# A change to a kernel

A Trainium2 kernel in Tile for eight cores. Each change is traced through the code before it is run; then its result is given, and at the end why.

## The inputs

From the reference program:

~~~python
kernel_name = 'mk_adj_resnorm_d4_adj_r2_861291'
~~~

The reference program's inputs, by name, type and shape, before any split over the cores:

~~~text
x: bfloat16 [8, 1024, 128]
adj: bfloat16 [8, 1024, 1024]
L0_gnn_weight: bfloat16 [256, 128]
L0_gnn_bias: bfloat16 [128]
L1_gnn_w_se: bfloat16 [3, 128]
L1_gnn_b_se: bfloat16 [3]
L1_gnn_conv1_w: bfloat16 [128, 128, 1]
L1_gnn_bn1_g: bfloat16 [128]
L1_gnn_bn1_b: bfloat16 [128]
L1_gnn_bn1_m: bfloat16 [128]
L1_gnn_bn1_v: bfloat16 [128]
L1_gnn_conv2_w: bfloat16 [128, 128, 17]
L1_gnn_bn2_g: bfloat16 [128]
L1_gnn_bn2_b: bfloat16 [128]
L1_gnn_bn2_m: bfloat16 [128]
L1_gnn_bn2_v: bfloat16 [128]
L1_gnn_w_msg: bfloat16 [128, 128]
L1_gnn_b_msg: bfloat16 [128]
L1_gnn_w_ih: bfloat16 [384, 256]
L1_gnn_b_ih: bfloat16 [384]
L1_gnn_w_hh: bfloat16 [384, 128]
L1_gnn_b_hh: bfloat16 [384]
L2_gnn_W_proj: bfloat16 [128, 128]
L2_gnn_a_w: bfloat16 [1, 65]
L2_gnn_bias: bfloat16 [128]
L3_gnn_W: bfloat16 [128, 128]
L3_gnn_conv_w: bfloat16 [4]
L3_gnn_conv_b: bfloat16 [1]
~~~

## The kernel

This version passes the check below. Lines that stand in the diff are not repeated here, as marked.

~~~python
import concourse.tile as tile
from concourse import bass, mybir
from concourse.masks import make_identity
F32 = mybir.dt.float32
BF = mybir.dt.bfloat16
ALU = mybir.AluOpType
ACT = mybir.ActivationFunctionType
LN_EPS = 1e-5
T = 8
P = 128
N = 1024
def input_shard_spec():
    graph = ("core_a", "core_b", "hbm")
    return {"x": (graph, None, None), "adj": (graph, None, None)}
def kernel(tc: tile.TileContext, ins: dict, outs: list) -> None:
    nc = tc.nc
    with (
        tc.sbuf_pool(name="sb", bufs=1) as sb,
        tc.sbuf_pool(name="wk", bufs=3) as wk,
        tc.psum_pool(name="pbig", bufs=3) as pbig,
        tc.psum_pool(name="pacc", bufs=2) as pacc,
        nc.allow_non_contiguous_dma(reason="small weight vectors"),
    ):
        build(nc, tc, ins, outs, sb, wk, pbig, pacc)
# ... lines 25 to 64 stand in the diff
    nc.sync.dma_start(out=wmsg[:], in_=ins["L1_gnn_w_msg"])
    wih = sb.tile([P, 3, 256], BF, name="wih")
    nc.sync.dma_start(out=wih[:], in_=ins["L1_gnn_w_ih"].rearrange("(a p) k -> p a k", p=P))
    whh = sb.tile([P, 3, P], BF, name="whh")
    nc.sync.dma_start(out=whh[:], in_=ins["L1_gnn_w_hh"].rearrange("(a p) k -> p a k", p=P))
    wproj = sb.tile([P, P], BF, name="wproj")
# ... lines 71 to 159 stand in the diff
        [whh[:, a, :] for a in range(3)] + [wproj[:], w3[:]]
    for i, s_ in enumerate(srcs):
        PE.transpose(pb[:, blk(i)], s_, ident[:])
    wT = sb.tile([P, 13, P], BF, name="wT")
# ... lines 164 to 201 stand in the diff
    V.tensor_scalar(out=sel[:, 0:18].rearrange("p (a b) -> p a b", b=3), in0=i3.broadcast_to([3, 6, 3]),
                    scalar1=-2.0, scalar2=None, op0=ALU.mult)
    for c, n in ((32, 6), (64, 3), (105, 3)):
        V.tensor_copy(out=sel[:, c:c + 3 * n].rearrange("p (a b) -> p a b", b=3), in_=i3.broadcast_to([3, n, 3]))
    crow = sb.tile([1, 3, P], BF, name="crow")
    G.memset(crow[:], 0.0)
    for k, c, n in ((0, 6, 6), (0, 15, 3), (0, 35, 3), (0, 41, 6), (0, 67, 6), (0, 108, 6),
                    (1, 15, 3), (1, 44, 3), (1, 70, 3), (1, 111, 3)):
        G.memset(crow[:, k, c:c + n], -1.0)
    G.memset(crow[:, 2, 73:82], 1.0)
# ... lines 212 to 219 stand in the diff
    V.tensor_copy(out=wrep[:], in_=ps[:, 128:256])
    perm = sb.tile([P, P], BF, name="perm")
# ... lines 222 to 415 stand in the diff
~~~

## The check

Each version is built for the chip and then run in the instruction-level simulator with its race detector on. The run must end, and the outputs must be finite and agree with the reference within bounds. A version can fail by a data race, a semaphore race, a deadlock, NaN or inf, wrong values, a read of memory that it has not written, or a refusal by the build. The simulator fills memory that was never written with NaN and refuses most reads of bytes that still belong to an earlier tile. Tile gives a tile its slot at its first write; tiles of one tag take their slots in the order in which the code first writes them, while other ready work may be reordered; a deadlock over slots is found when the kernel is built.

## Change 1, to the kernel above

~~~diff
--- before.py
+++ after.py
@@ -25,40 +25,53 @@
 def build(nc, tc, ins, outs, sb, wk, pbig, pacc):
     ins = {k: v[:] for k, v in ins.items()}
     V, S, G, PE = nc.vector, nc.scalar, nc.gpsimd, nc.tensor
+    order = {mybir.EngineType.PE, mybir.EngineType.Activation, mybir.EngineType.DVE, mybir.EngineType.Pool,
+             mybir.EngineType.SP}
+    mine = sb.tile([P, T, P], BF, name="mine")
+    with tc.manual_schedule(engines=order):
+        compute(nc, tc, ins, sb, wk, pbig, pacc, mine)
+    every = sb.tile([P, 8, T, P], BF, name="every")
+    with tc.collective(replica_groups=[list(range(8))], shared_outs=[every[:]], sems=1) as cc:
+        (recv,) = cc.sems
+        cc.remote_dma_broadcast_einops(every[:], mine[:], remote_sem=recv, repeat="R p t f -> S p R t f")
+        cc.wait_inc(recv, 16, acquire=[every[:]])
+    for r in range(8):
+        nc.sync.dma_start(out=outs[0][r].rearrange("(p t) d -> p t d", t=T), in_=every[:, r])
+def compute(nc, tc, ins, sb, wk, pbig, pacc, mine):
+    V, S, G, PE = nc.vector, nc.scalar, nc.gpsimd, nc.tensor
     def big():
         return pbig.tile([P, 1024], F32, name="big")
     def acc():
         return pacc.tile([P, 512], F32, name="acc")
     def blk(i):
         return slice(i * P, (i + 1) * P)
+    def half(k):
+        return slice(512 * k, 512 * k + 512)
+    def mm(o, l, r, start=True, stop=True):
+        PE.matmul(o, l, r, start=start, stop=stop, skip_group_check=not start)
+    ident = sb.tile([P, P], BF, name="ident")
+    make_identity(nc, ident[:])
     xs = sb.tile([P, T, P], BF, name="xs")
     adj = [sb.tile([P, N], BF, name=f"adj{t}") for t in range(T)]
-    nc.scalar.dma_start(out=xs[:], in_=ins["x"][0].rearrange("(t p) d -> p t d", p=P))
+    adjv = ins["adj"][0].rearrange("(p t) m -> t p m", t=T)
     w0 = sb.tile([P, 2, P], BF, name="w0")
+    nc.scalar.dma_start(out=xs[:], in_=ins["x"][0].rearrange("(p t) d -> p t d", t=T))
     nc.scalar.dma_start(out=w0[:], in_=ins["L0_gnn_weight"].rearrange("(a p) f -> p a f", p=P))
     for t in range(T):
-        nc.sync.dma_start(out=adj[t][:], in_=ins["adj"][0, t * P:(t + 1) * P, :])
-    vrows = sb.tile([8, P], BF, name="vrows")
-    for i, nm in enumerate(["bn1_g", "bn2_g", "bn1_v", "bn2_v", "bn1_m", "bn2_m", "bn1_b", "bn2_b"]):
-        nc.gpsimd.dma_start(out=vrows[i:i + 1, :], in_=ins["L1_gnn_" + nm].unsqueeze(0))
-    b0 = sb.tile([P, 2, 129], BF, name="b0")
+        nc.sync.dma_start(out=adj[t][:], in_=adjv[t])
+    b0 = sb.tile([P, 129], BF, name="b0")
     G.memset(b0[:], 0.0)
-    for j in range(2):
-        nc.scalar.dma_start(out=b0[0:1, j, 0:P], in_=ins["L0_gnn_bias"].unsqueeze(0))
-    bg = sb.tile([P, 512], BF, name="bg")
-    G.memset(bg[:], 0.0)
-    nc.scalar.dma_start(out=bg[0:1, 0:384], in_=ins["L1_gnn_b_ih"].unsqueeze(0))
-    nc.scalar.dma_start(out=bg[1:2, 0:256], in_=ins["L1_gnn_b_hh"][0:256].unsqueeze(0))
-    nc.scalar.dma_start(out=bg[1:2, 384:512], in_=ins["L1_gnn_b_hh"][256:384].unsqueeze(0))
-    bm = sb.tile([P, P], BF, name="bm")
-    G.memset(bm[:], 0.0)
-    nc.scalar.dma_start(out=bm[0:1, :], in_=ins["L1_gnn_b_msg"].unsqueeze(0))
+    nc.gpsimd.dma_start(out=b0[0:1, 0:P], in_=ins["L0_gnn_bias"].unsqueeze(0))
     ones = sb.tile([P, P], BF, name="ones")
     G.memset(ones[:], 1.0)
+    mhalf = sb.tile([P, T], F32, name="mhalf")
+    G.memset(mhalf[:], -0.5)
+    xw = sb.tile([P, T, 129], BF, name="xw")
+    G.memset(xw[:, :, 128:129], 1.0)
+    conv2 = sb.tile([P, P, 17], BF, name="conv2")
+    nc.sync.dma_start(out=conv2[:], in_=ins["L1_gnn_conv2_w"])
     conv1 = sb.tile([P, P], BF, name="conv1")
     nc.sync.dma_start(out=conv1[:], in_=ins["L1_gnn_conv1_w"].rearrange("o i k -> o (i k)"))
-    conv2 = sb.tile([P, P, 17], BF, name="conv2")
-    nc.sync.dma_start(out=conv2[:], in_=ins["L1_gnn_conv2_w"])
     wse = sb.tile([3, P], BF, name="wse")
     nc.sync.dma_start(out=wse[:], in_=ins["L1_gnn_w_se"])
     wmsg = sb.tile([P, P], BF, name="wmsg")
@@ -71,89 +84,109 @@
     nc.sync.dma_start(out=wproj[:], in_=ins["L2_gnn_W_proj"])
     w3 = sb.tile([P, P], BF, name="w3")
     nc.sync.dma_start(out=w3[:], in_=ins["L3_gnn_W"])
+    vrows = sb.tile([8, P], BF, name="vrows")
+    for i, nm in enumerate(["bn1_g", "bn2_g", "bn1_v", "bn2_v", "bn1_m", "bn2_m", "bn1_b", "bn2_b"]):
+        nc.gpsimd.dma_start(out=vrows[i:i + 1, :], in_=ins["L1_gnn_" + nm].unsqueeze(0))
     awc = sb.tile([P, 3], BF, name="awc")
     aw = ins["L2_gnn_a_w"]
+    nc.gpsimd.dma_start(out=awc[:, 2:3], in_=aw[0:1, 64:65].to_broadcast([P, 1]))
     for h in range(4):
         nc.gpsimd.dma_start(out=awc[32 * h:32 * h + 32, 0:2], in_=aw[0, 0:64].rearrange("(k d) -> d k", d=32))
-    nc.gpsimd.dma_start(out=awc[:, 2:3], in_=aw[0:1, 64:65].to_broadcast([P, 1]))
+    bm = sb.tile([P, P], BF, name="bm")
+    G.memset(bm[:], 0.0)
+    nc.gpsimd.dma_start(out=bm[0:1, :], in_=ins["L1_gnn_b_msg"].unsqueeze(0))
+    bg = sb.tile([P, 512], BF, name="bg")
+    G.memset(bg[:], 0.0)
+    nc.gpsimd.dma_start(out=bg[0:1, 0:384], in_=ins["L1_gnn_b_ih"].unsqueeze(0))
+    nc.gpsimd.dma_start(out=bg[1:2, 0:256], in_=ins["L1_gnn_b_hh"][0:256].unsqueeze(0))
+    nc.gpsimd.dma_start(out=bg[1:2, 384:512], in_=ins["L1_gnn_b_hh"][256:384].unsqueeze(0))
     cw = sb.tile([P, 5], BF, name="cw")
     nc.gpsimd.dma_start(out=cw[:, 0:4], in_=ins["L3_gnn_conv_w"].unsqueeze(0).to_broadcast([P, 4]))
     nc.gpsimd.dma_start(out=cw[:, 4:5], in_=ins["L3_gnn_conv_b"].unsqueeze(0).to_broadcast([P, 1]))
     b2 = sb.tile([P, P], BF, name="b2")
     nc.gpsimd.dma_start(out=b2[:], in_=ins["L2_gnn_bias"].unsqueeze(0).to_broadcast([P, P]))
-    ident = sb.tile([P, P], BF, name="ident")
-    make_identity(nc, ident[:])
-    mhalf = sb.tile([P, T], F32, name="mhalf")
-    G.memset(mhalf[:], -0.5)
-    wcol = sb.tile([P, 2], F32, name="wcol")
-    V.tensor_copy(out=wcol[:, 0:1], in_=awc[:, 2:3])
-    V.tensor_scalar(out=wcol[:, 1:2], in0=awc[:, 2:3], scalar1=0.2, scalar2=None, op0=ALU.mult)
-    cwf = sb.tile([P, 5], F32, name="cwf")
-    V.tensor_copy(out=cwf[:], in_=cw[:])
-    def rstd(dst, var_ap, eps, n):
-        tmp = wk.tile([P, n], F32, name=f"rs{n}")
-        V.tensor_scalar(out=tmp[:], in0=var_ap, scalar1=eps, scalar2=None, op0=ALU.add)
-        G.tensor_tensor(out=dst, in0=tmp[:], in1=mhalf[:, 0:n], op=ALU.pow)
+    def ln_tail(y, outs_, eps, st):
+        k = len(outs_)
+        mv = wk.tile([P, k, 2], F32, name=f"mv{k}")
+        rs = wk.tile([P, k], F32, name=f"rs{k}")
+        nb = wk.tile([P, k], F32, name=f"nb{k}")
+        for i in range(k):
+            V.bn_aggr(out=mv[:, i, :], in_=st[:, i])
+        G.tensor_scalar(out=rs[:], in0=mv[:, :, 1], scalar1=1.0, scalar2=eps, op0=ALU.mult, op1=ALU.add)
+        G.tensor_tensor(out=rs[:], in0=rs[:], in1=mhalf[:, 0:k], op=ALU.pow)
+        G.tensor_tensor(out=nb[:], in0=mv[:, :, 0], in1=rs[:], op=ALU.mult)
+        G.tensor_scalar(out=nb[:], in0=nb[:], scalar1=-1.0, scalar2=0.0, op0=ALU.mult, op1=ALU.add)
+        for i in range(k):
+            G.tensor_scalar(out=outs_[i], in0=y[:, i, :], scalar1=rs[:, i:i + 1], scalar2=nb[:, i:i + 1],
+                            op0=ALU.mult, op1=ALU.add)
     def layernorm(y, outs_, eps):
         k = len(outs_)
         st = wk.tile([P, k, 6], F32, name=f"st{k}")
-        mv = wk.tile([P, k, 2], F32, name=f"mv{k}")
-        rs = wk.tile([P, k], F32, name=f"rsd{k}")
         for i in range(k):
             V.bn_stats(out=st[:, i, :], in_=y[:, i, :])
-            V.bn_aggr(out=mv[:, i, :], in_=st[:, i, :])
-        rstd(rs[:], mv[:, :, 1], eps, k)
-        for i in range(k):
-            V.tensor_scalar(out=outs_[i], in0=y[:, i, :], scalar1=mv[:, i, 0:1], scalar2=rs[:, i:i + 1],
-                            op0=ALU.subtract, op1=ALU.mult)
-    def transpose_blocks(src, dst):
-        ps = big()
-        pb = ps[:].bitcast(BF)
-        for t in range(T):
-            PE.transpose(pb[:, blk(t)], src[:, t, :], ident[:])
-        V.tensor_copy(out=dst[:, 0:512], in_=pb[:, 0:512])
-        S.copy(out=dst[:, 512:1024], in_=pb[:, 512:1024])
+        ln_tail(y, outs_, eps, st)
     xT = sb.tile([P, N], BF, name="xT")
-    transpose_blocks(xs, xT)
-    xw = sb.tile([P, T, 129], BF, name="xw")
-    G.memset(xw[:, :, 128:129], 1.0)
-    ps = big()
+    ps = big()
+    pb = ps[:].bitcast(BF)
     for t in range(T):
-        PE.matmul(ps[:, blk(t)], xT[:, blk(t)], w0[:, 1, :], start=True, stop=True)
-    V.tensor_copy(out=xw[:, 0:4, 0:P], in_=ps[:, 0:512].rearrange("p (t f) -> p t f", f=P))
-    S.copy(out=xw[:, 4:8, 0:P], in_=ps[:, 512:1024].rearrange("p (t f) -> p t f", f=P))
+        PE.transpose(pb[:, blk(t)], xs[:, t, :], ident[:])
+    V.tensor_copy(out=xT[:, half(0)], in_=pb[:, half(0)])
+    S.copy(out=xT[:, half(1)], in_=pb[:, half(1)])
+    ps = big()
+    for t in range(T):
+        mm(ps[:, blk(t)], xT[:, blk(t)], w0[:, 1, :])
+    V.tensor_copy(out=xw[:, 0:4, 0:P], in_=ps[:, half(0)].rearrange("p (t f) -> p t f", f=P))
+    S.copy(out=xw[:, 4:8, 0:P], in_=ps[:, half(1)].rearrange("p (t f) -> p t f", f=P))
     AT = sb.tile([P, T, N], BF, name="AT")
     x1 = sb.tile([P, T, P], BF, name="x1")
     rinv = sb.tile([P, T], F32, name="rinv")
-    E1 = [sb.tile([P, N], BF, name=f"E1_{t}") for t in range(T)]
-    csum = sb.tile([P, T], F32, name="csum")
-    for tp in range(T // 2):
-        ps = big()
-        pb = ps[:].bitcast(BF).rearrange("p (t m n) -> p t m n", t=2, m=T)
-        for k in range(2):
-            t = 2 * tp + k
-            for m in range(T):
-                PE.transpose(pb[:, k, m, :], adj[t][:, blk(m)], ident[:])
-            if k == 0:
-                V.tensor_copy(out=AT[:, :, blk(t)], in_=pb[:, k])
-            else:
-                S.copy(out=AT[:, :, blk(t)], in_=pb[:, k])
-        a = acc()
-        PE.matmul(a[:, 0:258], ones[:], b0[:].rearrange("p a b -> p (a b)"), start=True, stop=True)
-        for k in range(2):
-            t = 2 * tp + k
-            PE.matmul(a[:, 129 * k:129 * k + 128], xT[:, blk(t)], w0[:, 0, :], start=False, stop=True,
-                      skip_group_check=True)
-            for m in range(T):
-                PE.matmul(a[:, 129 * k:129 * k + 129], AT[:, m, blk(t)], xw[:, m, :], start=False,
-                          stop=(m == T - 1), skip_group_check=True)
-        av = a[:, 0:258].rearrange("p (k f) -> p k f", k=2)
+    def a_trans(t):
+        ps = acc()
+        pb = ps[:].bitcast(BF).rearrange("p (m n) -> p m n", m=T)
+        src = adj[t][:].rearrange("p (q m) -> p m q", m=T)
+        for m in range(T):
+            PE.transpose(pb[:, m, :], src[:, m, :], ident[:])
+        (V.tensor_copy if t % 2 == 0 else S.copy)(out=AT[:, :, blk(t)], in_=pb)
+    l0 = {}
+    def l0_mm(t):
+        tp, k = divmod(t, 2)
+        if k == 0:
+            l0[tp] = big()
+        o = l0[tp][:, 512 * k:512 * k + 129]
+        mm(o, ones[:], b0[:])
+        PE.matmul(o[:, 0:P], xT[:, blk(t)], w0[:, 0, :], start=False, stop=True, skip_group_check=True)
+        for m in range(T):
+            mm(o, AT[:, m, blk(t)], xw[:, m, :], start=False)
+    def l0_ew(tp):
+        av = l0[tp][:].rearrange("p (k f) -> p k f", k=2)
         y = wk.tile([P, 2, P], F32, name="y")
         V.scalar_tensor_tensor(out=y[:], in0=av[:, :, 0:P], scalar=0.0, in1=xs[:, 2 * tp:2 * tp + 2, :],
                                op0=ALU.max, op1=ALU.add)
         V.tensor_scalar(out=rinv[:, 2 * tp:2 * tp + 2], in0=av[:, :, P], scalar1=1e-9, scalar2=None, op0=ALU.add)
         layernorm(y, [x1[:, 2 * tp, :], x1[:, 2 * tp + 1, :]], LN_EPS)
+    for t in range(T):
+        a_trans(t)
+        if t >= 1:
+            l0_mm(t - 1)
+        if t >= 2 and t % 2 == 0:
+            l0_ew(t // 2 - 1)
+    l0_mm(T - 1)
+    l0_ew(3)
     V.reciprocal(out=rinv[:], in_=rinv[:])
+    ps = acc()
+    pb = ps[:].bitcast(BF)
+    PE.transpose(pb[:, 0:8], vrows[:], ident[0:8, 0:8])
+    bnc = sb.tile([P, 8], F32, name="bnc")
+    V.tensor_copy(out=bnc[:], in_=pb[:, 0:8])
+    bsc = sb.tile([P, 2], F32, name="bsc")
+    bsh = sb.tile([P, 2], F32, name="bsh")
+    G.tensor_scalar(out=bsc[:], in0=bnc[:, 2:4], scalar1=1.0, scalar2=1e-5, op0=ALU.mult, op1=ALU.add)
+    G.tensor_tensor(out=bsc[:], in0=bsc[:], in1=mhalf[:, 0:2], op=ALU.pow)
+    G.tensor_tensor(out=bsc[:], in0=bsc[:], in1=bnc[:, 0:2], op=ALU.mult)
+    G.tensor_tensor(out=bsh[:], in0=bsc[:], in1=bnc[:, 4:6], op=ALU.mult)
+    G.tensor_tensor(out=bsh[:], in0=bnc[:, 6:8], in1=bsh[:], op=ALU.subtract)
+    c2s = sb.tile([P, P, 17], BF, name="c2s")
+    G.tensor_scalar(out=c2s[:], in0=conv2[:], scalar1=bsc[:, 1:2], scalar2=1.0, op0=ALU.mult, op1=ALU.mult)
     ps = big()
     pb = ps[:].bitcast(BF)
     srcs = [conv1[:], wmsg[:]] + [wih[:, a, 128 * k:128 * k + 128] for k in range(2) for a in range(3)] + \
@@ -164,38 +197,6 @@
     V.tensor_copy(out=wT[:], in_=pb[:, 0:13 * P].rearrange("p (a f) -> p a f", f=P))
     wcv1, wmsT, wi0, wi1, wh, w3T = (wT[:, 0, :], wT[:, 1, :], wT[:, 2:5, :], wT[:, 5:8, :], wT[:, 8:11, :],
                                      wT[:, 12, :])
-    ps = acc()
-    pb = ps[:].bitcast(BF)
-    PE.transpose(pb[:, 0:8], vrows[:], ident[0:8, 0:8])
-    bnc = sb.tile([P, 8], F32, name="bnc")
-    V.tensor_copy(out=bnc[:], in_=pb[:, 0:8])
-    bsc = sb.tile([P, 2], F32, name="bsc")
-    rstd(bsc[:], bnc[:, 2:4], 1e-5, 2)
-    V.tensor_tensor(out=bsc[:], in0=bsc[:], in1=bnc[:, 0:2], op=ALU.mult)
-    bsh = sb.tile([P, 2], F32, name="bsh")
-    V.tensor_tensor(out=bsh[:], in0=bsc[:], in1=bnc[:, 4:6], op=ALU.mult)
-    V.tensor_tensor(out=bsh[:], in0=bnc[:, 6:8], in1=bsh[:], op=ALU.subtract)
-    c2s = sb.tile([P, P, 17], BF, name="c2s")
-    V.tensor_scalar(out=c2s[:], in0=conv2[:], scalar1=bsc[:, 1:2], scalar2=None, op0=ALU.mult)
-    c2T = sb.tile([P, 17, P], BF, name="c2T")
-    for lo, hi in ((0, 8), (8, 16), (16, 17)):
-        ps = big()
-        pb = ps[:].bitcast(BF)
-        for k in range(lo, hi):
-            PE.transpose(pb[:, blk(k - lo)], c2s[:, :, k], ident[:])
-        eng = V.tensor_copy if lo != 8 else S.copy
-        eng(out=c2T[:, lo:hi, :], in_=pb[:, 0:(hi - lo) * P].rearrange("p (a f) -> p a f", f=P))
-    WV = sb.tile([P, 136], BF, name="WV")
-    V.tensor_copy(out=WV[:, 0:P], in_=wT[:, 11, :])
-    BD = sb.tile([P, 8], BF, name="BD")
-    G.memset(BD[:], 0.0)
-    for h in range(4):
-        hs = slice(32 * h, 32 * h + 32)
-        V.tensor_copy(out=BD[hs, h:h + 1], in_=awc[hs, 0:1])
-        V.tensor_copy(out=BD[hs, 4 + h:5 + h], in_=awc[hs, 1:2])
-    ps = acc()
-    PE.matmul(ps[:, 0:8], wproj[:], BD[:], start=True, stop=True)
-    V.tensor_copy(out=WV[:, P:136], in_=ps[:, 0:8])
     sel = sb.tile([3, P], BF, name="sel")
     G.memset(sel[:], 0.0)
     i3 = ident[0:3, 0:3].unsqueeze(1)
@@ -212,8 +213,8 @@
     G.memset(crow[:, 2, 96:105], 1.0)
     ps = acc()
     for k in range(3):
-        PE.matmul(ps[:, k:k + 1], crow[:, k, :], ones[0:1, 0:1], start=True, stop=True)
-    PE.matmul(ps[:, 128:256], wse[:], sel[:], start=True, stop=True)
+        mm(ps[:, k:k + 1], crow[:, k, :], ones[0:1, 0:1])
+    mm(ps[:, 128:256], wse[:], sel[:])
     lev = sb.tile([P, 3], F32, name="lev")
     V.tensor_copy(out=lev[:], in_=ps[:, 0:3])
     wrep = sb.tile([P, P], BF, name="wrep")
@@ -222,194 +223,304 @@
     G.memset(perm[:], 0.0)
     V.tensor_copy(out=perm[:, 0:32], in_=ident[:, 32:64])
     V.tensor_copy(out=perm[:, 64:96], in_=ident[:, 96:128])
+    wcol = sb.tile([P, 2], F32, name="wcol")
+    V.tensor_copy(out=wcol[:, 0:1], in_=awc[:, 2:3])
+    V.tensor_scalar(out=wcol[:, 1:2], in0=awc[:, 2:3], scalar1=0.2, scalar2=None, op0=ALU.mult)
+    cwf = sb.tile([P, 5], F32, name="cwf")
+    V.tensor_copy(out=cwf[:], in_=cw[:])
+    E1 = [sb.tile([P, N], BF, name=f"E1_{t}") for t in range(T)]
+    E2 = [sb.tile([P, N], BF, name=f"E2_{t}") for t in range(T)]
+    exps, masks = [], []
+    for dst, srcf, col in ((E1, lambda t: adj[t][:], 0), (E2, lambda t: AT[:, t, :], 1)):
+        for t in range(T):
+            def e(dst=dst, srcf=srcf, col=col, t=t):
+                S.activation(out=dst[t][:], in_=srcf(t), func=ACT.Exp, scale=wcol[:, col:col + 1])
+            def m_(dst=dst, srcf=srcf, t=t):
+                V.scalar_tensor_tensor(out=dst[t][:], in0=srcf(t), scalar=1e-5, in1=dst[t][:], op0=ALU.is_gt,
+                                       op1=ALU.mult)
+            exps.append(e)
+            masks.append(m_)
+    def do_exps(n):
+        for _ in range(min(n, len(exps))):
+            exps.pop(0)()
+    def do_masks(n):
+        for _ in range(min(n, len(masks))):
+            masks.pop(0)()
+    c2T = sb.tile([P, 17, P], BF, name="c2T")
+    do_exps(3)
+    do_masks(2)
+    def taps(lo, hi, copy):
+        ps = big()
+        pb = ps[:].bitcast(BF)
+        for k in range(lo, hi):
+            PE.transpose(pb[:, blk(k - lo)], c2s[:, :, k], ident[:])
+        copy(out=c2T[:, lo:hi, :], in_=pb[:, 0:(hi - lo) * P].rearrange("p (a f) -> p a f", f=P))
     x1T = sb.tile([P, N], BF, name="x1T")
-    transpose_blocks(x1, x1T)
+    ps = big()
+    pb = ps[:].bitcast(BF)
+    for t in range(T):
+        PE.transpose(pb[:, blk(t)], x1[:, t, :], ident[:])
+    V.tensor_copy(out=x1T[:, half(0)], in_=pb[:, half(0)])
+    S.copy(out=x1T[:, half(1)], in_=pb[:, half(1)])
+    taps(0, 9, V.tensor_copy)
+    taps(9, 17, S.copy)
     h1 = sb.tile([P, N + 16], BF, name="h1")
     G.memset(h1[:, 0:8], 0.0)
     G.memset(h1[:, N + 8:N + 16], 0.0)
+    h1v = h1[:, 8:N + 8].rearrange("c (p t) -> c t p", t=T)
     ps = big()
     for k in range(2):
-        PE.matmul(ps[:, 512 * k:512 * k + 512], wcv1, x1T[:, 512 * k:512 * k + 512], start=True, stop=True)
-        S.activation(out=h1[:, 8 + 512 * k:520 + 512 * k], in_=ps[:, 512 * k:512 * k + 512], func=ACT.Relu,
-                     bias=bsh[:, 0:1], scale=bsc[:, 0:1])
+        mm(ps[:, half(k)], wcv1, x1T[:, half(k)])
+    S.activation(out=h1v, in_=ps[:].rearrange("c (t p) -> c t p", t=T), func=ACT.Relu, bias=bsh[:, 0:1],
+                 scale=bsc[:, 0:1])
     ps = big()
     for k in range(2):
-        PE.matmul(ps[:, 512 * k:512 * k + 512], wrep[:], x1T[:, 512 * k:512 * k + 512], start=True, stop=True)
-    s32 = sb.tile([P, N], F32, name="s32")
+        mm(ps[:, half(k)], wrep[:], x1T[:, half(k)])
+    s32 = sb.tile([P, N], F32, name="s32", tag="f32a")
     S.copy(out=s32[0:64, :], in_=ps[0:64, :])
     S.activation(out=s32[64:128, :], in_=ps[64:128, :], func=ACT.Square, bias=lev[64:128, 2:3])
     sH = sb.tile([P, N], BF, name="sH")
+    dL = sb.tile([P, N], BF, name="dL")
+    dR = sb.tile([P, N], BF, name="dR")
     V.tensor_copy(out=sH[:], in_=s32[:])
     V.scalar_tensor_tensor(out=s32[:], in0=sH[:], scalar=lev[:, 0:1], in1=s32[:], op0=ALU.mult, op1=ALU.add)
     V.tensor_copy(out=sH[:], in_=s32[:])
-    dL = sb.tile([P, N], BF, name="dL")
     V.scalar_tensor_tensor(out=dL[:], in0=sH[:], scalar=lev[:, 1:2], in1=s32[:], op0=ALU.mult, op1=ALU.add)
-    dR = sb.tile([P, N], BF, name="dR")
-    ps = big()
-    for k in range(2):
-        PE.matmul(ps[:, 512 * k:512 * k + 512], perm[:], dL[:, 512 * k:512 * k + 512], start=True, stop=True)
-    S.copy(out=dR[:], in_=ps[:])
     msg = sb.tile([P, T, P], BF, name="msg")
     for k in range(2):
         ps = acc()
-        PE.matmul(ps[:], ones[:], bm[:].unsqueeze(1).broadcast_to([P, 4, P]), start=True, stop=True)
+        mm(ps[:], ones[:], bm[:].unsqueeze(1).broadcast_to([P, 4, P]))
         for t in range(4):
-            PE.matmul(ps[:, blk(t)], x1T[:, blk(4 * k + t)], wmsT, start=False, stop=True, skip_group_check=True)
+            mm(ps[:, blk(t)], x1T[:, blk(4 * k + t)], wmsT, start=False)
         S.activation(out=msg[:, 4 * k:4 * k + 4, :], in_=ps[:].rearrange("p (t d) -> p t d", t=4), func=ACT.Relu)
     xcT = sb.tile([P, N], BF, name="xcT")
+    x1q = x1T[:].rearrange("c (t p) -> c p t", t=T)
     ps = big()
     for k in range(2):
-        o = ps[:, 512 * k:512 * k + 512]
+        o = ps[:, half(k)]
         for j in range(17):
             PE.matmul(o, c2T[:, j, :], h1[:, 512 * k + j:512 * k + j + 512], start=(j == 0), stop=False)
-        PE.matmul(o, ident[:], x1T[:, 512 * k:512 * k + 512], start=False, stop=True)
-        S.activation(out=xcT[:, 512 * k:512 * k + 512], in_=o, func=ACT.Relu, bias=bsh[:, 1:2])
+        PE.matmul(o, ident[:], x1q[:, 64 * k:64 * k + 64, :], start=False, stop=True)
+        if k == 0:
+            ps2 = big()
+            for kk in range(2):
+                mm(ps2[:, half(kk)], perm[:], dL[:, half(kk)])
+            do_exps(3)
+            S.copy(out=dR[:], in_=ps2[:])
+            do_exps(3)
+            do_masks(4)
+        S.activation(out=xcT[:].rearrange("c (t p) -> c p t", t=T)[:, 64 * k:64 * k + 64, :],
+                     in_=o.rearrange("c (p t) -> c p t", t=T), func=ACT.Relu, bias=bsh[:, 1:2])
     nmT = sb.tile([P, N], BF, name="nmT")
     ag = [acc(), acc()]
-    for m in range(T):
+    kms = {}
+    def dist(m):
         ps = big()
         for k in range(2):
-            PE.matmul(ps[:, 512 * k:512 * k + 512], dL[:, blk(m)], dR[:, 512 * k:512 * k + 512], start=True, stop=True)
+            mm(ps[:, half(k)], dL[:, blk(m)], dR[:, half(k)])
         km = wk.tile([P, N], BF, name="km")
         S.activation(out=km[:], in_=ps[:], func=ACT.Exp, scale=-1.0)
         V.tensor_tensor(out=km[:], in0=km[:], in1=AT[:, m, :], op=ALU.mult)
-        for k in range(2):
-            PE.matmul(ag[k][:], msg[:, m, :], km[:, 512 * k:512 * k + 512], start=(m == 0), stop=(m == T - 1))
-    for k in range(2):
-        V.tensor_copy(out=nmT[:, 512 * k:512 * k + 512], in_=ag[k][:])
+        kms[m] = km
+    def nmp(m):
+        for k in range(2):
+            PE.matmul(ag[k][:], msg[:, m, :], kms[m][:, half(k)], start=(m == 0), stop=(m == T - 1))
+    for m in range(T):
+        dist(m)
+        if m >= 2:
+            nmp(m - 2)
+        if m % 2 == 1:
+            do_masks(1)
+    nmp(T - 2)
+    nmp(T - 1)
+    V.tensor_copy(out=nmT[:, half(0)], in_=ag[0][:])
+    S.copy(out=nmT[:, half(1)], in_=ag[1][:])
     x2 = sb.tile([P, T, P], BF, name="x2")
-    for tp in range(T // 2):
+    x2T = sb.tile([P, N], BF, name="x2T")
+    gp, gr, gn = {}, {}, {}
+    def gate_mm(tp):
         ps = big()
         for k in range(2):
             t = 2 * tp + k
-            o = ps[:, 512 * k:512 * k + 512]
-            PE.matmul(o, ones[:], bg[:], start=True, stop=True)
-            PE.matmul(o[:, 0:256], x1T[:, blk(t)], wh[:, 0:2, :], start=False, stop=True, skip_group_check=True)
-            PE.matmul(o[:, 384:512], x1T[:, blk(t)], wh[:, 2, :], start=False, stop=True, skip_group_check=True)
-            PE.matmul(o[:, 0:384], xcT[:, blk(t)], wi0, start=False, stop=True, skip_group_check=True)
-            PE.matmul(o[:, 0:384], nmT[:, blk(t)], wi1, start=False, stop=True, skip_group_check=True)
-        pv = ps[:].rearrange("p (k f) -> p k f", k=2)
+            o = ps[:, half(k)]
+            mm(o, ones[:], bg[:])
+            mm(o[:, 0:256], x1T[:, blk(t)], wh[:, 0:2, :], start=False)
+            mm(o[:, 384:512], x1T[:, blk(t)], wh[:, 2, :], start=False)
+            mm(o[:, 0:384], xcT[:, blk(t)], wi0, start=False)
+            mm(o[:, 0:384], nmT[:, blk(t)], wi1, start=False)
+        gp[tp] = ps[:].rearrange("p (k f) -> p k f", k=2)
+        gr[tp] = wk.tile([P, 2, 256], BF, name="rz")
+        S.activation(out=gr[tp][:], in_=gp[tp][:, :, 0:256], func=ACT.Tanh, scale=0.5)
+    def gate_n(tp):
+        ga = wk.tile([P, 2, P], F32, name="ga")
+        V.scalar_tensor_tensor(out=ga[:], in0=gr[tp][:, :, 0:P], scalar=1.0, in1=gp[tp][:, :, 384:512], op0=ALU.add,
+                               op1=ALU.mult)
+        V.scalar_tensor_tensor(out=ga[:], in0=ga[:], scalar=0.5, in1=gp[tp][:, :, 256:384], op0=ALU.mult, op1=ALU.add)
+        gn[tp] = wk.tile([P, 2, P], BF, name="nn")
+        S.activation(out=gn[tp][:], in_=ga[:], func=ACT.Tanh)
+    def gate_out(tp):
+        nn = gn[tp]
         xx = x1[:, 2 * tp:2 * tp + 2, :]
-        rz = wk.tile([P, 2, 256], BF, name="rz")
-        S.activation(out=rz[:], in_=pv[:, :, 0:256], func=ACT.Tanh, scale=0.5)
-        ga = wk.tile([P, 2, P], F32, name="ga")
-        V.scalar_tensor_tensor(out=ga[:], in0=rz[:, :, 0:P], scalar=1.0, in1=pv[:, :, 384:512], op0=ALU.add, op1=ALU.mult)
-        V.scalar_tensor_tensor(out=ga[:], in0=ga[:], scalar=0.5, in1=pv[:, :, 256:384], op0=ALU.mult, op1=ALU.add)
-        nn = wk.tile([P, 2, P], BF, name="nn")
-        S.activation(out=nn[:], in_=ga[:], func=ACT.Tanh)
         V.tensor_tensor(out=nn[:], in0=xx, in1=nn[:], op=ALU.subtract)
-        V.scalar_tensor_tensor(out=nn[:], in0=rz[:, :, P:256], scalar=-1.0, in1=nn[:], op0=ALU.add, op1=ALU.mult)
+        V.scalar_tensor_tensor(out=nn[:], in0=gr[tp][:, :, P:256], scalar=-1.0, in1=nn[:], op0=ALU.add, op1=ALU.mult)
         y = wk.tile([P, 2, P], F32, name="y")
         V.scalar_tensor_tensor(out=y[:], in0=xx, scalar=4.0, in1=nn[:], op0=ALU.mult, op1=ALU.add)
         layernorm(y, [x2[:, 2 * tp, :], x2[:, 2 * tp + 1, :]], 4 * LN_EPS)
-    E2 = [sb.tile([P, N], BF, name=f"E2_{t}") for t in range(T)]
-    for t in range(T):
-        S.activation(out=E1[t][:], in_=adj[t][:], func=ACT.Exp, scale=wcol[:, 0:1])
-        V.scalar_tensor_tensor(out=E1[t][:], in0=adj[t][:], scalar=1e-5, in1=E1[t][:], op0=ALU.is_gt, op1=ALU.mult,
-                               accum_out=csum[:, t:t + 1])
-        S.activation(out=E2[t][:], in_=AT[:, t, :], func=ACT.Exp, scale=wcol[:, 1:2])
-        V.scalar_tensor_tensor(out=E2[t][:], in0=AT[:, t, :], scalar=1e-5, in1=E2[t][:], op0=ALU.is_gt, op1=ALU.mult)
-    x2T = sb.tile([P, N], BF, name="x2T")
-    transpose_blocks(x2, x2T)
+    WV = sb.tile([P, 136], BF, name="WV")
+    BD = sb.tile([P, 8], BF, name="BD")
+    G.memset(BD[:], 0.0)
+    for h in range(4):
+        hs = slice(32 * h, 32 * h + 32)
+        V.tensor_copy(out=BD[hs, h:h + 1], in_=awc[hs, 0:1])
+        V.tensor_copy(out=BD[hs, 4 + h:5 + h], in_=awc[hs, 1:2])
     uf = sb.tile([P, T, 4], F32, name="uf")
     rf = sb.tile([P, T, 4], F32, name="rf")
+    qf = sb.tile([P, T, 4], F32, name="qf")
     hq = sb.tile([P, T, 4, 33], BF, name="hq")
-    qf = sb.tile([P, T, 4], F32, name="qf")
     du = sb.tile([P, T, 4, P], BF, name="du")
-    for tp in range(T // 2):
+    x2b = sb.tile([P, T, P], F32, name="x2b", tag="f32b")
+    def proj(tp):
+        ts_ = slice(2 * tp, 2 * tp + 2)
         ps = acc()
-        for k in range(2):
-            PE.matmul(ps[:, 136 * k:136 * k + 136], x2T[:, blk(2 * tp + k)], WV[:], start=True, stop=True)
+        pb = ps[:].bitcast(BF)
+        for k in range(2):
+            PE.transpose(pb[:, blk(k)], x2[:, 2 * tp + k, :], ident[:])
+        cols = slice(256 * tp, 256 * tp + 256)
+        S.copy(out=x2T[:, cols], in_=pb[:, 0:256])
+        ps = acc()
+        for k in range(2):
+            mm(ps[:, 136 * k:136 * k + 136], x2T[:, blk(2 * tp + k)], WV[:])
         pv = ps[:, 0:272].rearrange("p (k f) -> p k f", k=2)
-        ts_ = slice(2 * tp, 2 * tp + 2)
         S.activation(out=uf[:, ts_, :], in_=pv[:, :, 128:132], func=ACT.Exp, scale=0.8)
         S.activation(out=rf[:, ts_, :], in_=pv[:, :, 132:136], func=ACT.Exp, scale=0.8)
         S.activation(out=qf[:, ts_, :], in_=pv[:, :, 132:136], func=ACT.Exp, scale=0.2)
         for k in range(2):
             t = 2 * tp + k
+            V.tensor_scalar(out=du[:, t, 0, :], in0=ident[:], scalar1=uf[:, t, 0:1], scalar2=None, op0=ALU.mult)
             V.tensor_tensor(out=hq[:, t, :, 0:32], in0=pv[:, k, 0:128].rearrange("p (h d) -> p h d", h=4),
                             in1=qf[:, t, :].unsqueeze(2).broadcast_to([P, 4, 32]), op=ALU.mult)
-            V.tensor_copy(out=hq[:, t, :, 32], in_=qf[:, t, :])
-    for h in range(4):
+        V.tensor_copy(out=hq[:, ts_, :, 32], in_=qf[:, ts_, :])
+    ps = acc()
+    mm(ps[:, 0:8], wproj[:], BD[:])
+    V.tensor_copy(out=WV[:, 0:P], in_=wT[:, 11, :])
+    V.tensor_copy(out=WV[:, P:136], in_=ps[:, 0:8])
+    for tp in range(4):
+        gate_mm(tp)
+        do_exps(2)
+        gate_n(tp)
+        if tp >= 1:
+            gate_out(tp - 1)
+        if tp >= 2:
+            proj(tp - 2)
+    gate_out(3)
+    do_masks(2)
+    proj(2)
+    do_masks(2)
+    proj(3)
+    do_exps(16)
+    do_masks(16)
+    for h in range(1, 4):
         for t in range(T):
             G.tensor_scalar(out=du[:, t, h, :], in0=ident[:], scalar1=uf[:, t, h:h + 1], scalar2=1.0, op0=ALU.mult,
                             op1=ALU.mult)
-    agg = sb.tile([P, T, 4, 32], F32, name="agg")
-    for h in range(4):
-        a = acc()
-        av = a[:, 0:264].rearrange("p (t d) -> p t d", t=T)
-        for j in range(T):
-            ps = big()
-            for i in range(T):
-                PE.matmul(ps[:, blk(i)], E1[i][:, blk(j)], du[:, i, h, :], start=True, stop=True)
-            R = wk.tile([P, N], BF, name="R")
-            if j % 4 == 3:
-                V.scalar_tensor_tensor(out=R[:], in0=ps[:], scalar=rf[:, j, h:h + 1], in1=E2[j][:], op0=ALU.mult,
-                                       op1=ALU.max)
-            else:
-                S.activation(out=R[:], in_=ps[:], func=ACT.Copy, scale=rf[:, j, h:h + 1])
-                V.tensor_tensor(out=R[:], in0=R[:], in1=E2[j][:], op=ALU.max)
-            for i in range(T):
-                PE.matmul(av[:, i, :], R[:, blk(i)], hq[:, j, h, :], start=(j == 0 and i == 0), stop=(j == T - 1),
-                          skip_group_check=True)
-        den = wk.tile([P, T], F32, name="den")
-        V.reciprocal(out=den[:], in_=av[:, :, 32])
-        V.tensor_tensor(out=agg[:, :, h, :], in0=av[:, :, 0:32], in1=den[:].unsqueeze(2).broadcast_to([P, T, 32]),
-                        op=ALU.mult)
+    G.tensor_tensor(out=x2b[:], in0=x2[:], in1=b2[:].unsqueeze(1).broadcast_to([P, T, P]), op=ALU.add)
+    y3 = sb.tile([P, T, P], F32, name="y3", tag="f32a")
+    st3 = sb.tile([P, T, 4, 6], F32, name="st3")
+    aggs, Rs = {}, {}
+    units = [(h, j) for h in range(4) for j in range(T)]
+    def att(u):
+        h, j = units[u]
+        ps = big()
+        for i in range(T):
+            mm(ps[:, blk(i)], E1[i][:].rearrange("p (q m) -> p m q", m=T)[:, j, :], du[:, i, h, :])
+        R = wk.tile([P, N], BF, name="R")
+        if u % 6 == 5:
+            V.scalar_tensor_tensor(out=R[:], in0=ps[:], scalar=rf[:, j, h:h + 1], in1=E2[j][:], op0=ALU.mult,
+                                   op1=ALU.max)
+        else:
+            S.activation(out=R[:], in_=ps[:], func=ACT.Copy, scale=rf[:, j, h:h + 1])
+            V.tensor_tensor(out=R[:], in0=R[:], in1=E2[j][:], op=ALU.max)
+        Rs[u] = R
+    def att_agg(u):
+        h, j = units[u]
+        if j == 0:
+            aggs[h] = acc()
+        av = aggs[h][:, 0:264].rearrange("p (t d) -> p t d", t=T)
+        for i in range(T):
+            PE.matmul(av[:, i, :], Rs[u][:, blk(i)], hq[:, j, h, :], start=(j == 0 and i == 0), stop=(j == T - 1),
+                      skip_group_check=True)
+        if j == T - 1:
+            hs = slice(32 * h, 32 * h + 32)
+            den = wk.tile([P, T], F32, name="den")
+            z = wk.tile([P, T, 32], F32, name="z")
+            V.reciprocal(out=den[:], in_=av[:, :, 32])
+            V.tensor_tensor(out=z[:], in0=av[:, :, 0:32], in1=den[:].unsqueeze(2).broadcast_to([P, T, 32]),
+                            op=ALU.mult)
+            E_ = V if h == 3 else G
+            E_.tensor_tensor(out=z[:], in0=z[:], in1=x2b[:, :, hs], op=ALU.add)
+            V.scalar_tensor_tensor(out=z[:], in0=z[:], scalar=0.5, in1=z[:], op0=ALU.mult, op1=ALU.max)
+            E_.tensor_tensor(out=y3[:, :, hs], in0=z[:], in1=x2[:, :, hs], op=ALU.add)
+            for t in range(T):
+                V.bn_stats(out=st3[:, t, h, :], in_=y3[:, t, hs])
+    for u in range(32):
+        att(u)
+        if u >= 2:
+            att_agg(u - 2)
+    att_agg(30)
+    att_agg(31)
     x3 = sb.tile([P, T, P], BF, name="x3")
-    for tp in range(T // 2):
+    x3T = sb.tile([P, N], BF, name="x3T")
+    h3 = sb.tile([P, T, P], F32, name="h3", tag="f32b")
+    c = sb.tile([P, T, P], BF, name="c3")
+    for tp in range(4):
         ts_ = slice(2 * tp, 2 * tp + 2)
-        z = wk.tile([P, 2, P], F32, name="z")
-        V.tensor_tensor(out=z[:], in0=agg[:, ts_].rearrange("p t h d -> p t (h d)"), in1=x2[:, ts_, :], op=ALU.add)
-        V.tensor_tensor(out=z[:], in0=z[:], in1=b2[:].unsqueeze(1).broadcast_to([P, 2, P]), op=ALU.add)
-        V.scalar_tensor_tensor(out=z[:], in0=z[:], scalar=0.5, in1=z[:], op0=ALU.mult, op1=ALU.max)
-        y = wk.tile([P, 2, P], F32, name="y")
-        V.tensor_tensor(out=y[:], in0=z[:], in1=x2[:, ts_, :], op=ALU.add)
-        layernorm(y, [x3[:, 2 * tp, :], x3[:, 2 * tp + 1, :]], LN_EPS)
-    x3T = sb.tile([P, N], BF, name="x3T")
-    transpose_blocks(x3, x3T)
-    h3 = sb.tile([P, T, P], F32, name="h3")
-    c = sb.tile([P, T, P], BF, name="c3")
-    ps = big()
-    for t in range(T):
-        PE.matmul(ps[:, blk(t)], x3T[:, blk(t)], w3T, start=True, stop=True)
-    pv = ps[:].rearrange("p (t f) -> p t f", t=T)
-    S.copy(out=h3[:], in_=pv)
-    V.tensor_scalar(out=c[:], in0=pv, scalar1=cwf[:, 3:4], scalar2=None, op0=ALU.mult)
-    mine = sb.tile([P, T, P], BF, name="mine")
+        ln_tail(y3[:, ts_, :], [x3[:, 2 * tp, :], x3[:, 2 * tp + 1, :]], LN_EPS, st3[:, ts_])
+    for tp in range(4):
+        ts_ = slice(2 * tp, 2 * tp + 2)
+        ps = acc()
+        pb = ps[:].bitcast(BF)
+        for k in range(2):
+            PE.transpose(pb[:, blk(k)], x3[:, 2 * tp + k, :], ident[:])
+        cols = slice(256 * tp, 256 * tp + 256)
+        V.tensor_copy(out=x3T[:, cols], in_=pb[:, 0:256])
+        ps = acc()
+        for k in range(2):
+            mm(ps[:, blk(k)], x3T[:, blk(2 * tp + k)], w3T)
+        pv = ps[:, 0:256].rearrange("p (t f) -> p t f", t=2)
+        V.tensor_scalar(out=c[:, ts_, :], in0=pv, scalar1=cwf[:, 3:4], scalar2=None, op0=ALU.mult)
+        S.copy(out=h3[:, ts_, :], in_=pv)
     for step in (2, 1, 0):
         hk = sb.tile([P, T, P], F32, name=f"hk{step}")
-        if step:
-            V.tensor_scalar(out=hk[:], in0=h3[:], scalar1=cwf[:, step:step + 1], scalar2=None, op0=ALU.mult)
-        else:
-            V.tensor_scalar(out=hk[:], in0=h3[:], scalar1=cwf[:, 0:1], scalar2=cwf[:, 4:5], op0=ALU.mult, op1=ALU.add)
-        cn = sb.tile([P, T, P], BF, name=f"c_{step}")
-        for tp in range(T // 2):
-            ts_ = slice(2 * tp, 2 * tp + 2)
+        s2 = cwf[:, 4:5] if step == 0 else 0.0
+        cn = sb.tile([P, T, P], BF, name=f"c_{step}") if step else None
+        for g in range(2):
+            gs = slice(4 * g, 4 * g + 4)
+            G.tensor_scalar(out=hk[:, gs, :], in0=h3[:, gs, :], scalar1=cwf[:, step:step + 1], scalar2=s2, op0=ALU.mult,
+                            op1=ALU.add)
             a = acc()
-            for k in range(2):
+            if step:
                 for m in range(T):
-                    PE.matmul(a[:, blk(k)], AT[:, m, blk(2 * tp + k)], c[:, m, :], start=(m == 0), stop=(m == T - 1))
-            if step:
-                for k in range(2):
-                    t = 2 * tp + k
+                    for k in range(4):
+                        PE.matmul(a[:, blk(k)], AT[:, m, blk(4 * g + k)], c[:, m, :], start=(m == 0 and k == 0),
+                                  stop=(m == T - 1), skip_group_check=True)
+                for k in range(4):
+                    t = 4 * g + k
                     V.scalar_tensor_tensor(out=cn[:, t, :], in0=a[:, blk(k)], scalar=rinv[:, t:t + 1], in1=hk[:, t, :],
                                            op0=ALU.mult, op1=ALU.add)
-            else:
-                z = wk.tile([P, 2, P], F32, name="z")
+                continue
+            for k in range(4):
+                for m in range(T):
+                    PE.matmul(a[:, blk(k)], AT[:, m, blk(4 * g + k)], c[:, m, :], start=(m == 0 and k == 0),
+                              stop=(m == T - 1), skip_group_check=True)
+            for k2 in range(2):
+                ts_ = slice(4 * g + 2 * k2, 4 * g + 2 * k2 + 2)
+                z = wk.tile([P, 2, P], F32, name="z2")
                 for k in range(2):
-                    t = 2 * tp + k
-                    V.scalar_tensor_tensor(out=z[:, k, :], in0=a[:, blk(k)], scalar=rinv[:, t:t + 1], in1=hk[:, t, :],
-                                           op0=ALU.mult, op1=ALU.add)
+                    t = 4 * g + 2 * k2 + k
+                    V.scalar_tensor_tensor(out=z[:, k, :], in0=a[:, blk(2 * k2 + k)], scalar=rinv[:, t:t + 1],
+                                           in1=hk[:, t, :], op0=ALU.mult, op1=ALU.add)
                 V.scalar_tensor_tensor(out=z[:], in0=z[:], scalar=0.2, in1=z[:], op0=ALU.mult, op1=ALU.max)
                 y = wk.tile([P, 2, P], F32, name="y")
                 V.tensor_tensor(out=y[:], in0=z[:], in1=x3[:, ts_, :], op=ALU.add)
-                layernorm(y, [mine[:, 2 * tp, :], mine[:, 2 * tp + 1, :]], LN_EPS)
+                layernorm(y, [mine[:, t, :] for t in range(ts_.start, ts_.stop)], LN_EPS)
         c = cn
-    every = sb.tile([P, 8, T, P], BF, name="every")
-    with tc.collective(replica_groups=[list(range(8))], shared_outs=[every[:]], sems=1) as cc:
-        (recv,) = cc.sems
-        cc.remote_dma_broadcast_einops(every[:], mine[:], remote_sem=recv, repeat="R p t f -> S p R t f")
-        cc.wait_inc(recv, 16, acquire=[every[:]])
-    for r in range(8):
-        nc.sync.dma_start(out=outs[0][r].rearrange("(t p) d -> p t d", p=P), in_=every[:, r])
~~~

### Trace

1. Hunks in order.
   - Lines 25-64: the work moves into `compute` under `tc.manual_schedule`. `mine`, `every` and the collective sit outside it. Rows are now split as `(p t)`, `b0` shrinks to [P,129], and `mhalf`, `xw` and `conv2` move up.
   - Lines 71-159: the weight DMAs are reordered. There is a new `ln_tail` on GpSimd, layer 0 becomes `a_trans`/`l0_mm`/`l0_ew` on tags "acc" and "big", and the `bnc`/`bsc`/`bsh`/`c2s` block moves up.
   - Lines 164-219: the old taps, WV and BD block is removed from here, and the selector matmuls use `mm`.
   - Line 222 to the end: E1/E2 work becomes the lists `exps` and `masks`, popped by `do_exps(n)` and `do_masks(n)`. Distances, gates, projection and attention are software-pipelined. `s32`/`y3` share "f32a", and `x2b`/`h3` share "f32b".

2. Row permutation: does AT still pair with xw?
   - `adjv` gives adj[t][p, m] = adj[8p+t, m].
   - `src = adj[t][:].rearrange("p (q m) -> p m q", m=T)` picks columns 8q+m, so the transpose writes AT[q, m, 128t+p] = adj[8p+t, 8q+m].
   - `xw[:, m, :]` at partition q holds row 8q+m, because xs uses `"(p t) d -> p t d"`.
   - The contraction over (q, m) is complete, and the output is written back with `"(p t) d -> p t d"`. The permutation is consistent here.
   - The convolution needs natural order: `h1v` scatters (t,p) to 8p+t, and `x1q` reads x1T in that order. `xcT` is written back through `"c (t p) -> c p t"`. These agree.

3. PSUM for layer 0.
   - `a_trans` puts 8×128 bf16 = 2048 bytes into one acc bank. `l0_mm` uses columns 512k to 512k+128, one bank per k.
   - Each `mm(o, ones[:], b0[:])` has start=True and clears only its own bank, as the Trainium skill's page on PSUM describes the zero region. The later matmuls there use start=False.
   - At t=2, `l0_mm(1)` precedes `l0_ew(0)`. At t=6, `l0_mm(5)` precedes `l0_ew(2)`. The last pair is `l0_mm(7)`, `l0_ew(3)`. Every half is filled before it is read.

4. Are the `ln_tail` operands legal on GpSimd? `y`, `mv`, `rs`, `nb` and `mhalf` are all SBUF tiles, as are `bnc`, `bsc` and `conv2`. None of these GpSimd instructions has a PSUM operand. `mhalf` is set before its first use.

5. Slots.
   - km has 3 slots. `dist(m)` needs the slot of km[m-3], whose last reader `nmp(m-3)` was written in trip m-1. For m=3 that is `nmp(0)`, written at m=2.
   - R behaves the same: att(3) follows att_agg(0), and att(31) follows att_agg(28).
   - `ag` is two acc tiles first written in `nmp(0)`; the msg tiles before them have their readers already written. No other acc tile is first written until `ag` has been copied out.
   - "f32a": the last read of s32 (the dL instruction) comes before the first write of y3. "f32b": x2b is last read under `att_agg(31)`, and h3 follows.
   - No cycle is found.

6. Space. Old s32, agg and h3 took 12288 bytes where f32a and f32b take 8192, and the old `c_0` tile of 2048 is gone. New are st3 with 768 and z2 with 3×1024. The net change is negative against a version that fits.

7. The exps and masks lists are popped by separate counts. Does each mask follow its exp?
   - Each list holds 16 entries: indices 0-7 are E1[0..7], and 8-15 are E2[0..7].
   - After `c2T`: `do_exps(3)` pops exps 0,1,2, and `do_masks(2)` pops masks 0,1. In step.
   - In the xcT loop, under `if k == 0:` (one trip only): `do_exps(3)` pops 3,4,5; a second `do_exps(3)` pops 6,7,8; `do_masks(4)` pops masks 2,3,4,5. Totals: 9 exps, 6 masks.
   - In the dist loop, `if m % 2 == 1: do_masks(1)`: m=1 pops mask 6, m=3 mask 7, m=5 mask 8, m=7 mask 9. Totals: 9 exps, 10 masks.
   - Mask 8 is E2[0], whose exp, index 8, has been written. Mask 9 is E2[1], and its exp, index 9, has not.

8. Is there any other exp call before that point?
   - Between the first `do_exps(3)` and the dist loop there are only the two calls under `k == 0`. `taps`, h1, s32 and msg pop nothing.
   - Exp 9 is popped by `do_exps(2)` in the gate loop at tp=0, after the whole dist loop in program order.

9. What mask 9 does. The instruction is `V.scalar_tensor_tensor(out=dst[t][:], in0=srcf(t), scalar=1e-5, in1=dst[t][:], op0=ALU.is_gt, op1=ALU.mult)` with dst=E2 and t=1.
   - in1 is all of E2[1], 1024 bf16 per partition. Tag "E2_1" has one tile in a bufs=1 pool, and nothing writes it earlier. This instruction is therefore both the tile's first write and its first read.
   - Could reordering save it? Exp 9 writes the same tile later in program order, so the dependency makes the exp follow the mask. The order `manual_schedule` keeps does not help either. The read precedes any write.

10. What follows if the read were let through.
   - The bytes are NaN, and 0 or 1 times NaN is NaN in E2[1].
   - Then exp 9, at tp=0, overwrites E2[1] with unmasked exponentials, and mask 9 is already spent.
   - Attention at j=1 would take the max with unmasked E2[1], so non-edges get weight and the values go wrong.

11. Remaining places, briefly.
   - The gate loop pops exps 9-15 by tp=3. `do_masks(2)`, `do_masks(2)` and `do_masks(16)` then pop masks 10-15, each after its exp.
   - Diffusion: start is set only at m=0, k=0 in each acc bank. The other k's find cleared bits and overwrite, which is the first idiom the PSUM page of the Trainium skill gives for several groups in one bank.
   - `st3[:, ts_]` gives bn_aggr [P,4,6] per row tile, four groups of 32. The Trainium skill does not say more about that operand.

12. Weighing. The fault of steps 7-9 is certain on every schedule: the tenth mask reads E2[1] before anything has written it. NaN on the way and the missing mask are later consequences of the same miscount. The forecast is a refusal for reading memory that was never written.

Verdict before the run: it reads memory that it has not written, or goes out of bounds (chance of passing: 4 in 100).

### Result

The version read memory that it had not written, or went out of bounds.

~~~text
concourse.bass_interp.WorkerFailure: Worker process crashed during simulation: 1 (exit code 1), 2 (exit code 1), 3 (exit code 1), 4 (exit code 1), 5 (exit code 1), 6 (exit code 1), 7 (exit code 1), 8 (exit code 1)
Worker 1 raised RuntimeError: Attempt to read data for sbuf tensor E2_1_522 (id: 81) accessed memory that's uninitialized
(The other workers' errors are in this exception's `raised`, and on stderr.)
~~~

## Trying a fix

Steps 7 to 9 found it: the tenth mask, popped at `m=7`, is the "E2_1" of Worker 1's message. A mask may be written only after its exp. Bounding `do_masks` by `len(masks) - len(exps)` supplies that at every call, so no count needs tuning.

~~~diff
--- before.py
+++ after.py
@@ -245,5 +245,5 @@
             exps.pop(0)()
     def do_masks(n):
-        for _ in range(min(n, len(masks))):
+        for _ in range(min(n, len(masks) - len(exps))):
             masks.pop(0)()
     c2T = sb.tile([P, 17, P], BF, name="c2T")
~~~

At `m=7` both lists hold 7 entries, so nothing is popped. The gate loop empties `exps`; the later calls then pop masks 9 and 10, 11 and 12, and 13 to 15, all before `att(0)`. No tile is added and no first write of a shared tag changes its order. The remaining risk is a second fault, in values or a race, in the parts that the crash hid; the traced layouts and PSUM groups make that unlikely. Chance of passing: 86 in 100.

The patched version passed the check.

The run confirms that holding each mask behind its exp is enough in the simulator; the patched version was not run on a chip. The patch cures the fault: mask 9 now works on written exponentials and is still applied. It gives up that mask's place in the `dist` loop, so it comes after `gate_out(3)`. Popping one more exp before `m = 7` would have kept that place.

## Why change 1 failed

The rule comes from the check: bytes must be written before they are read, and a mask reads its own output tile through `in1=dst[t][:]`. The kernel before the change wrote each Exp directly before its own mask, so no count could part them.

A chip would be harmed by the failing version's own order (not run): the mask works on stale bytes, then exp 9 overwrites `E2[1]` and no mask for it is left, so attention takes the max with unmasked values.

The trace in hindsight. Steps 7 to 9 decided it, and they hold. The message settles the question in step 9 of whether reordering could save the read: it did not. Step 11 leaves the `bn_aggr` operand of four groups as an open doubt; the patched version keeps that operand, so the simulator accepts it. Step 10's unmasked values are an inference from the order of the pops and were not run. No step rested on left-out lines.

To carry over. When a producer and its in-place consumer are queued in separate lists and popped by separate counts, sum both counts at every consumer call, loop trips included, and check that after each consumer call at least as many producers as consumers have been popped.
